# Graph attention with layernorm: finer waits in the first group, a head/tail split of the last group's value matmuls, and normalisation moved to the scalar engine

A Trainium2 kernel in raw Bass, reviewed for correctness before it was run.

## The reference

~~~python
import numpy as np
import jax
import jax.numpy as jnp
def _softmax(x, axis=-1):
    return jax.nn.softmax(x, axis=axis)
def _gelu(x):
    return jax.nn.gelu(x, approximate=True)
def _silu(x):
    return jax.nn.silu(x)
def _sigmoid(x):
    return jax.nn.sigmoid(x)
def _layernorm(x, axis=-1, eps=1e-05):
    m = jnp.mean(x, axis=axis, keepdims=True)
    v = jnp.var(x, axis=axis, keepdims=True)
    return (x - m) / jnp.sqrt(v + eps)
def _scatter_add(tgt, idx, src, axis=0):
    return tgt.at[idx].add(src)
def _segment_sum(src, seg, n):
    return jax.ops.segment_sum(src, seg, n)
kernel_name = 'mk_adj_resnorm_d1_adj_r2_537992'
def setup_inputs(seed: int=0):
    np.random.seed(seed)
    _w = jnp.asarray
    def _rec_inputs():
        import jax
        import jax.numpy as jnp
        _gk = jax.random.key(seed)
        x = -0.0002422 + 1 * jax.random.normal(jax.random.fold_in(_gk, 1), (128, 128, 512), jnp.float32)
        _a = jax.random.bernoulli(jax.random.fold_in(_gk, 2), 0.125, (128, 128, 128))
        adj = _a.astype(jnp.int32)
        return (x, adj)
    x, adj = _rec_inputs()
    def _L0_gnn_setup():
        import jax, jax.numpy as jnp
        import numpy as np
        IN_DIM = 512
        OUT_DIM = 512
        BATCH = 128
        NUM_OBJS = 100
        key = jax.random.key(seed)
        k1, k2, k3, k4, k5 = jax.random.split(key, 5)
        stdv = 1.0 / np.sqrt(OUT_DIM)
        feature = jax.random.normal(k1, (BATCH, NUM_OBJS, IN_DIM), dtype=jnp.float32)
        graph = jax.random.randint(k2, (BATCH, NUM_OBJS, NUM_OBJS), 0, 2, dtype=jnp.int32)
        weight = jax.random.uniform(k3, (IN_DIM, OUT_DIM), dtype=jnp.float32, minval=-stdv, maxval=stdv)
        wq = jax.random.uniform(k4, (IN_DIM, OUT_DIM), dtype=jnp.float32, minval=-stdv, maxval=stdv)
        wk = jax.random.uniform(k5, (IN_DIM, OUT_DIM), dtype=jnp.float32, minval=-stdv, maxval=stdv)
        return {'feature': feature, 'graph': graph, 'weight': weight, 'wq': wq, 'wk': wk}
    _L0_gnn_all = _L0_gnn_setup()
    _L0_gnn_in = {k: v for k, v in _L0_gnn_all.items() if k in ('weight', 'wq', 'wk')}
    del _L0_gnn_all
    return {'x': x, 'adj': adj, 'L0_gnn_weight': _L0_gnn_in['weight'], 'L0_gnn_wq': _L0_gnn_in['wq'], 'L0_gnn_wk': _L0_gnn_in['wk']}
def reference(x, adj, L0_gnn_weight, L0_gnn_wq, L0_gnn_wk):
    import jax
    import jax.numpy as jnp
    def _L0_gnn_ref(feature, graph, weight, wq, wk):
        import jax, jax.numpy as jnp
        import numpy as np
        IN_DIM = 512
        OUT_DIM = 512
        BATCH = 128
        NUM_OBJS = 100
        output = jnp.einsum('bni,io->bno', feature, weight)
        q = jnp.einsum('bni,io->bno', feature, wq)
        k = jnp.einsum('bni,io->bno', feature, wk)
        alpha = jnp.einsum('bno,bmo->bnm', q, k)
        alpha = jnp.maximum(alpha, 0.0) * (graph != 0).astype(alpha.dtype)
        alpha = jax.nn.softmax(alpha, axis=1)
        return jnp.einsum('bnm,bmo->bno', alpha, output)
    x = _layernorm(x + _L0_gnn_ref(x, adj, L0_gnn_weight, L0_gnn_wq, L0_gnn_wk), axis=-1)
    return x
_drawn_inputs = setup_inputs
def setup_inputs(seed=0):
    import zlib
    import numpy as np
    out = dict(_drawn_inputs(seed))
    spreads = {}
    factors = {}
    for name, (base, spread) in spreads.items():
        noise = np.random.default_rng([zlib.crc32(name.encode()), seed]).standard_normal(out[name].shape)
        drawn = base * np.exp(spread * noise) if base else spread * noise
        out[name] = jnp.asarray(drawn.astype(out[name].dtype))
    for name, factor in factors.items():
        out[name] = (out[name] * factor).astype(out[name].dtype)
    return out
~~~

## The kernel before

This version passed the check below.

~~~python
from contextlib import ExitStack
import concourse.bass as bass
from concourse import mybir
F32 = mybir.dt.float32
F32R = mybir.dt.float32r
I32 = mybir.dt.int32
ALU = mybir.AluOpType
ACT = mybir.ActivationFunctionType
AX_X = mybir.AxisListType.X
P = 128
G = 4
BANK = 512
EPS = 1e-5
def graph_attention_layernorm(nc, xt, x, adjt, w, wqt, wkt, out):
    groups, _, chunks, cols = xt.shape
    nodes = x.shape[1]
    d = x.shape[2]
    assert nodes == P and chunks * P == d == BANK and cols == G * nodes and G == chunks == 4
    assert groups % 2 == 0 and groups >= 6
    last_group = groups - 1
    half = (d + nodes) // 2
    w_tail = half - nodes
    v_from = BANK - half
    alpha_from = v_from + d
    x_g = x.rearrange("(g b) n d -> g n b d", b=G)
    out_g = out.rearrange("(g b) n d -> g n b d", b=G)
    ctx = ExitStack()
    with ctx:
        def sb(name, shape, dt=F32):
            return ctx.enter_context(nc.sbuf_tensor(name, shape, dt))
        def sem(name):
            return ctx.enter_context(nc.semaphore(name))
        w_raw = sb("w_raw", [P, chunks, d])
        wqt_raw = sb("wqt_raw", [P, chunks, d])
        wkt_raw = sb("wkt_raw", [P, chunks, d])
        m_hi = sb("m_hi", [P, chunks, d], F32R)
        m_lo = sb("m_lo", [P, chunks, d], F32R)
        w_hi = sb("w_hi", [P, chunks, half], F32R)
        w_lo = sb("w_lo", [P, chunks, half], F32R)
        wy_hi = sb("wy_hi", [P, chunks, G, half], F32R)
        wy_lo = sb("wy_lo", [P, chunks, G, half], F32R)
        xt_in = [sb(f"xt_in{s}", [P, chunks, cols]) for s in range(2)]
        xt_hi = [sb(f"xt_hi{s}", [P, chunks, cols], F32R) for s in range(2)]
        xt_lo = [sb(f"xt_lo{s}", [P, chunks, cols], F32R) for s in range(2)]
        x_in = [sb(f"x_in{s}", [P, G, d]) for s in range(2)]
        adj_in = [sb(f"adj_in{s}", [P, cols], I32) for s in range(2)]
        result = x_in
        v_hi = sb("v_hi", [P, G, d], F32R)
        v_lo = sb("v_lo", [P, G, d], F32R)
        masked = sb("masked", [P, cols])
        shifted = sb("shifted", [P, cols])
        expd = sb("expd", [P, cols])
        prob = sb("prob", [P, cols])
        p_hi = sb("p_hi", [P, cols], F32R)
        p_lo = sb("p_lo", [P, cols], F32R)
        row_max = sb("row_max", [P, G])
        row_sum = sb("row_sum", [P, G])
        row_inv = sb("row_inv", [P, G])
        stats = sb("stats", [P, G, 6])
        mean_gap, mean_sum, square_sum = sb("mean_gap", [P, G]), sb("mean_sum", [P, G]), sb("square_sum", [P, G])
        gap_term, square_term = sb("gap_term", [P, G]), sb("square_term", [P, G])
        mean = sb("mean", [P, G])
        var_eps = sb("var_eps", [P, G])
        minus_half = sb("minus_half", [P, G])
        rstd = sb("rstd", [P, G])
        wq_hi, wq_lo, wk_hi, wk_lo = v_hi, v_lo, xt_hi[1], xt_lo[1]
        pair = [ctx.enter_context(nc.psum_tensor(f"pair{i}", [P, 2 * BANK], F32)) for i in range(4)]
        bank = [pair[i // 2][:, (i % 2) * BANK:(i % 2 + 1) * BANK] for i in range(8)]
        v_of = [pair[b][:, v_from:alpha_from] for b in range(G)]
        alpha_of = [pair[b][:, alpha_from:alpha_from + nodes] for b in range(G)]
        def attended(g_is_last, b):
            return bank[b if g_is_last else 4 + b]
        wqk_loaded = [sem(f"wqk_loaded{o}") for o in range(chunks)]
        w_loaded = sem("w_loaded")
        xt_loaded = [sem(f"xt_loaded{s}") for s in range(2)]
        x_loaded = [sem(f"x_loaded{s}") for s in range(2)]
        adj_loaded = [sem(f"adj_loaded{s}") for s in range(2)]
        stored = [sem(f"stored{s}") for s in range(2)]
        m_done = sem("m_done")
        yt_done = sem("yt_done")
        v_done = sem("v_done")
        attn_done = sem("attn_done")
        wqk_hi_done = sem("wqk_hi_done")
        m_hi_done, w_hi_done = sem("m_hi_done"), sem("w_hi_done")
        xt_hi_done = sem("xt_hi_done")
        y_hi_done = sem("y_hi_done")
        v_hi_done = sem("v_hi_done")
        exp_done = sem("exp_done")
        p_hi_done = sem("p_hi_done")
        wqk_split, m_split, w_split = sem("wqk_split"), sem("m_split"), sem("w_split")
        xt_split = sem("xt_split")
        y_split = sem("y_split")
        v_split = sem("v_split")
        masked_done = sem("masked_done")
        max_done, clamp_done, shift_done = sem("max_done"), sem("clamp_done"), sem("shift_done")
        sum_done, inv_done, prob_done, p_split = (
            sem("sum_done"), sem("inv_done"), sem("prob_done"), sem("p_split"))
        residual_done = sem("residual_done")
        stats_done = sem("stats_done")
        halves_added, terms_done, var_done, normalised = (
            sem("halves_added"), sem("terms_done"), sem("var_done"), sem("normalised"))
        half_set, rstd_done = sem("half_set"), sem("rstd_done")
        softmax_parts = [(0, 3), (3, 4)]
        norm_parts = [(0, 2), (2, 3), (3, 4)]
        block = ctx.enter_context(nc.Block())
        def load_qk_weights(queue, o):
            queue.dma_start(wqt_raw[:, o, :], wqt[:, o, :]).then_inc(wqk_loaded[o], 16)
            queue.dma_start(wkt_raw[:, o, :], wkt[:, o, :]).then_inc(wqk_loaded[o], 16)
        @block.sync
        def _(sp):
            def load_xt(g, s):
                sp.dma_start(xt_in[s][:, :, :], xt[g, :, :, :]).then_inc(xt_loaded[s], 16)
            def load_adj(g, s):
                sp.dma_start(adj_in[s][:, :], adjt[g, :, :]).then_inc(adj_loaded[s], 16)
            def load_x(g, s):
                sp.dma_start(x_in[s][:, :, :], x_g[g, :, :, :]).then_inc(x_loaded[s], 16)
            def group(g, s, use, next_xt=True):
                sp.wait_ge(masked_done, (g + 1) * G)
                load_adj(g + 2, s)
                if next_xt:
                    sp.wait_ge(xt_split, (g + 2) * chunks)
                    load_xt(g + 3, 1 - s)
                sp.wait_ge(normalised, g + 1)
                sp.dma_start(out_g[g, :, :, :], result[s][:, :, :]).then_inc(stored[s], 16)
                sp.wait_ge(stored[s], use * 16)
                load_x(g + 2, s)
            for o in range(0, chunks, 2):
                load_qk_weights(sp, o)
            sp.dma_start(w_raw[:, :, :], w).then_inc(w_loaded, 16)
            load_xt(1, 1)
            load_adj(0, 0)
            load_x(0, 0)
            load_adj(1, 1)
            load_x(1, 1)
            sp.wait_ge(xt_split, chunks)
            load_xt(2, 0)
            with sp.Fori(0, groups // 2 - 2) as r:
                group(r * 2, 0, r + 1)
                group(r * 2 + 1, 1, r + 1)
            group(last_group - 3, 0, groups // 2 - 1)
            group(last_group - 2, 1, groups // 2 - 1, next_xt=False)
            sp.wait_ge(normalised, last_group)
            sp.dma_start(out_g[last_group - 1, :, :, :], result[0][:, :, :]).then_inc(stored[0], 16)
            for n, (b0, b1) in enumerate(norm_parts):
                sp.wait_ge(normalised, last_group + n + 1)
                sp.dma_start(out_g[last_group, :, b0:b1, :], result[1][:, b0:b1, :]).then_inc(stored[1], 16)
            sp.wait_ge(stored[0], groups // 2 * 16)
            sp.wait_ge(stored[1], (groups // 2 - 1 + len(norm_parts)) * 16)
        @block.tensor
        def _(pe):
            for o in range(chunks):
                pe.wait_ge(wqk_split, 2 * (o + 1))
                for i in range(chunks):
                    c = slice(i * P, (i + 1) * P)
                    terms = [(wq_hi, wk_hi), (wq_hi, wk_lo), (wq_lo, wk_hi)]
                    for n, (q, k) in enumerate(terms):
                        last = nc.tensor.matmul(bank[4 + i], q[:, o, c], k[:, o, :], start=o == n == 0,
                                                stop=o == chunks - 1 and n == len(terms) - 1)
                    if o == chunks - 1:
                        last.then_inc(m_done, 1)
            pe.wait_ge(m_split, chunks)
            def attend(b, last_one=False):
                c = slice(b * P, (b + 1) * P)
                terms = [(p_hi, v_hi), (p_hi, v_lo), (p_lo, v_hi)]
                for n, (p, v) in enumerate(terms):
                    last = nc.tensor.matmul(attended(last_one, b), p[:, c], v[:, b, :],
                                            start=n == 0, stop=n == len(terms) - 1)
                last.then_inc(attn_done, 1)
            def group(g, s, first=False):
                hi, lo = xt_hi[s], xt_lo[s]
                pe.wait_ge(xt_split, (g + 1) * chunks)
                for j in range(chunks):
                    if not first and j in (0, 2):
                        pe.wait_ge(masked_done, (g - 1) * G + j // 2 + 1)
                    c = slice(j * P, (j + 1) * P)
                    for i in range(chunks):
                        terms = [(m_hi, hi), (m_hi, lo), (m_lo, hi)]
                        for n, (m, t) in enumerate(terms):
                            last = nc.tensor.matmul(bank[j], m[:, i, c], t[:, i, :], start=i == n == 0,
                                                    stop=i == chunks - 1 and n == len(terms) - 1)
                    last.then_inc(yt_done, 1)
                if not first:
                    pe.wait_ge(p_split, g)
                    for b in range(G):
                        attend(b)
                pe.wait_ge(y_split, (g + 1) * chunks)
                if first:
                    pe.wait_ge(w_split, 2)
                for b in range(G):
                    if not first and b >= 2:
                        pe.wait_ge(residual_done, (g - 1) * G + (b - 1) * 2)
                    c = slice(b * P, (b + 1) * P)
                    for i in range(chunks):
                        terms = [(hi, w_hi, wy_hi), (hi, w_lo, wy_lo), (lo, w_hi, wy_hi)]
                        for n, (t, wn, wyn) in enumerate(terms):
                            first_term, last_term = i == n == 0, i == chunks - 1 and n == len(terms) - 1
                            nc.tensor.matmul(pair[b][:, v_from:BANK], t[:, i, c], wn[:, i, :],
                                             start=first_term, stop=last_term)
                            last = nc.tensor.matmul(pair[b][:, BANK:BANK + half], t[:, i, c], wyn[:, i, b, :],
                                                    start=first_term, stop=last_term)
                    last.then_inc(v_done, 1)
            group(0, 0, first=True)
            with pe.Fori(0, groups // 2 - 1) as r:
                group(r * 2 + 1, 1)
                group(r * 2 + 2, 0)
            group(last_group, 1)
            for n, (b0, b1) in enumerate(softmax_parts):
                pe.wait_ge(p_split, last_group + n + 1)
                for b in range(b0, b1):
                    attend(b, last_one=True)
        @block.scalar
        def _(act):
            for o in range(1, chunks, 2):
                load_qk_weights(act, o)
            act.dma_start(xt_in[0][:, :, :], xt[0, :, :, :]).then_inc(xt_loaded[0], 16)
            for o in range(chunks):
                act.wait_ge(wqk_loaded[o], 32)
                nc.scalar.copy(wq_hi[:, o, :], wqt_raw[:, o, :]).then_inc(wqk_hi_done, 1)
                nc.scalar.copy(wk_hi[:, o, :], wkt_raw[:, o, :]).then_inc(wqk_hi_done, 1)
            def split_xt(s, i):
                nc.scalar.copy(xt_hi[s][:, i, :], xt_in[s][:, i, :]).then_inc(xt_hi_done, 1)
            act.wait_ge(xt_loaded[0], 16)
            for i in range(chunks):
                split_xt(0, i)
            for i in range(chunks):
                act.wait_ge(m_done, i + 1)
                nc.scalar.copy(m_hi[:, i, :], bank[4 + i]).then_inc(m_hi_done, 1)
            act.wait_ge(w_loaded, 16)
            nc.scalar.copy(w_hi[:, :, :], w_raw[:, :, 0:half]).then_inc(w_hi_done, 1)
            for b in range(G):
                nc.scalar.copy(wy_hi[:, :, b, 0:w_tail], w_raw[:, :, half:d]).then_inc(w_hi_done, 1)
            def exponent(n, b0, b1):
                c = slice(b0 * P, b1 * P)
                act.wait_ge(shift_done, n)
                nc.scalar.activation(expd[:, c], shifted[:, c], ACT.Exp).then_inc(exp_done, 1)
            def split_p(n, b0, b1):
                c = slice(b0 * P, b1 * P)
                act.wait_ge(prob_done, n)
                nc.scalar.copy(p_hi[:, c], prob[:, c]).then_inc(p_hi_done, 1)
            def split_y(g, j):
                act.wait_ge(yt_done, g * chunks + j + 1)
                nc.scalar.copy(wy_hi[:, j, :, w_tail:half],
                               bank[j].rearrange("p (b n) -> p b n", b=G)).then_inc(y_hi_done, 1)
            def split_v(g, b):
                act.wait_ge(v_done, g * G + b + 1)
                nc.scalar.copy(v_hi[:, b, :], v_of[b]).then_inc(v_hi_done, 1)
            def group(g, s, use_next, first=False, last=False):
                if not last:
                    act.wait_ge(xt_loaded[1 - s], use_next * 16)
                    split_xt(1 - s, 0)
                    split_xt(1 - s, 1)
                split_y(g, 0)
                if not first:
                    exponent(g, 0, G)
                if not last:
                    split_xt(1 - s, 2)
                split_y(g, 1)
                if not first:
                    split_p(g, 0, G)
                if not last:
                    split_xt(1 - s, 3)
                split_y(g, 2)
                split_y(g, 3)
                for b in range(G):
                    if last and b == G - 1:
                        exponent(groups, *softmax_parts[0])
                        split_p(groups, *softmax_parts[0])
                    split_v(g, b)
            group(0, 0, 1, first=True)
            with act.Fori(0, groups // 2 - 1) as r:
                group(r * 2 + 1, 1, r + 2)
                group(r * 2 + 2, 0, r + 2)
            group(last_group, 1, 0, last=True)
            exponent(groups + 1, *softmax_parts[1])
            split_p(groups + 1, *softmax_parts[1])
        @block.vector
        def _(dve):
            def split(lo, whole, hi):
                return nc.vector.tensor_tensor(lo, whole, hi.bitcast(F32), ALU.subtract)
            def split_xt(g, s, i):
                dve.wait_ge(xt_hi_done, g * chunks + i + 1)
                split(xt_lo[s][:, i, :], xt_in[s][:, i, :], xt_hi[s][:, i, :]).then_inc(xt_split, 1)
            for o in range(chunks):
                for n, (lo, whole, hi) in enumerate([(wq_lo, wqt_raw, wq_hi), (wk_lo, wkt_raw, wk_hi)]):
                    dve.wait_ge(wqk_hi_done, 2 * o + n + 1)
                    split(lo[:, o, :], whole[:, o, :], hi[:, o, :]).then_inc(wqk_split, 1)
            for i in range(chunks):
                split_xt(0, 0, i)
            for i in range(chunks):
                dve.wait_ge(m_hi_done, i + 1)
                split(m_lo[:, i, :], bank[4 + i], m_hi[:, i, :]).then_inc(m_split, 1)
            dve.wait_ge(w_hi_done, 1)
            split(w_lo[:, :, :], w_raw[:, :, 0:half], w_hi[:, :, :]).then_inc(w_split, 1)
            for b in range(G):
                dve.wait_ge(w_hi_done, b + 2)
                last_split = split(wy_lo[:, :, b, 0:w_tail], w_raw[:, :, half:d], wy_hi[:, :, b, 0:w_tail])
            last_split.then_inc(w_split, 1)
            def split_y(g, j):
                dve.wait_ge(y_hi_done, g * chunks + j + 1)
                split(wy_lo[:, j, :, w_tail:half], bank[j].rearrange("p (b n) -> p b n", b=G),
                      wy_hi[:, j, :, w_tail:half]).then_inc(y_split, 1)
            def split_v_and_mask(g, s, b):
                dve.wait_ge(v_hi_done, g * G + b + 1)
                split(v_lo[:, b, :], v_of[b], v_hi[:, b, :]).then_inc(v_split, 1)
                c = slice(b * P, (b + 1) * P)
                nc.vector.scalar_tensor_tensor(out=masked[:, c], in0=adj_in[s][:, c], scalar=0.0,
                                               in1=alpha_of[b], op0=ALU.not_equal,
                                               op1=ALU.mult).then_inc(masked_done, 1)
            def by_batch(t, b0, b1):
                return t[:, b0 * P:b1 * P].rearrange("p (b n) -> p b n", b=b1 - b0)
            def over_n(t, b0, b1):
                return t[:, b0:b1].unsqueeze(2).to_broadcast([P, b1 - b0, nodes])
            def shift(n, masked_by, b0, b1):
                dve.wait_ge(masked_done, masked_by)
                nc.vector.reduce_max(row_max[:, b0:b1], by_batch(masked, b0, b1), AX_X).then_inc(max_done, 1)
                dve.wait_ge(max_done, n)
                nc.vector.tensor_scalar(row_max[:, b0:b1], row_max[:, b0:b1], 0.0, None,
                                        ALU.max).then_inc(clamp_done, 1)
                dve.wait_ge(clamp_done, n)
                nc.vector.scalar_tensor_tensor(out=by_batch(shifted, b0, b1), in0=by_batch(masked, b0, b1),
                                               scalar=0.0, in1=over_n(row_max, b0, b1), op0=ALU.max,
                                               op1=ALU.subtract).then_inc(shift_done, 1)
            def divide(n, b0, b1):
                dve.wait_ge(exp_done, n)
                nc.vector.reduce_sum(row_sum[:, b0:b1], by_batch(expd, b0, b1), AX_X).then_inc(sum_done, 1)
                dve.wait_ge(sum_done, n)
                nc.vector.reciprocal(row_inv[:, b0:b1], row_sum[:, b0:b1]).then_inc(inv_done, 1)
                dve.wait_ge(inv_done, n)
                nc.vector.tensor_tensor(by_batch(prob, b0, b1), by_batch(expd, b0, b1),
                                        over_n(row_inv, b0, b1), ALU.mult).then_inc(prob_done, 1)
            def split_p(n, b0, b1):
                c = slice(b0 * P, b1 * P)
                dve.wait_ge(p_hi_done, n)
                split(p_lo[:, c], prob[:, c], p_hi[:, c]).then_inc(p_split, 1)
            def residual(g, s, b, last_one):
                dve.wait_ge(attn_done, g * G + b + 1)
                nc.vector.tensor_tensor(x_in[s][:, b, :], attended(last_one, b), x_in[s][:, b, :],
                                        ALU.add).then_inc(residual_done, 1)
            def statistics(g, s, b):
                dve.wait_ge(residual_done, g * G + b + 1)
                nc.vector.bn_stats(stats[:, b, :], x_in[s][:, b, :]).then_inc(stats_done, 1)
            def moments(g, n, s, b0, b1, last_one=False):
                residual(g, s, b0, last_one)
                for b in range(b0 + 1, b1):
                    residual(g, s, b, last_one)
                    statistics(g, s, b - 1)
                statistics(g, s, b1 - 1)
                c = slice(b0, b1)
                mean_even, mean_odd = stats[:, c, 1], stats[:, c, 4]
                dve.wait_ge(stats_done, g * G + b1)
                nc.vector.tensor_tensor(mean_gap[:, c], mean_even, mean_odd, ALU.subtract)
                nc.vector.tensor_tensor(mean_sum[:, c], mean_even, mean_odd, ALU.add)
                nc.vector.tensor_tensor(square_sum[:, c], stats[:, c, 2], stats[:, c, 5],
                                        ALU.add).then_inc(halves_added, 1)
                dve.wait_ge(halves_added, n)
                nc.vector.scalar_tensor_tensor(out=gap_term[:, c], in0=mean_gap[:, c], scalar=0.25,
                                               in1=mean_gap[:, c], op0=ALU.mult, op1=ALU.mult)
                nc.vector.tensor_scalar(mean[:, c], mean_sum[:, c], 0.5, None, ALU.mult)
                nc.vector.tensor_scalar(square_term[:, c], square_sum[:, c], 1.0 / d, EPS, ALU.mult,
                                        ALU.add).then_inc(terms_done, 1)
                dve.wait_ge(terms_done, n)
                nc.vector.tensor_tensor(var_eps[:, c], square_term[:, c], gap_term[:, c],
                                        ALU.add).then_inc(var_done, 1)
            def normalise(n, s, b0, b1):
                dve.wait_ge(rstd_done, n)
                for b in range(b0, b1):
                    last = nc.vector.tensor_scalar(result[s][:, b, :], x_in[s][:, b, :],
                                                   mean[:, b:b + 1], rstd[:, b:b + 1],
                                                   ALU.subtract, ALU.mult)
                last.then_inc(normalised, 1)
            def group(g, s, use, first=False, last=False):
                use_before = use if s == 1 else use - 1
                if not first:
                    split_v_and_mask(g - 1, 1 - s, G - 1)
                    shift(g, g * G, 0, G)
                split_y(g, 0)
                if not first:
                    divide(g, 0, G)
                split_y(g, 1)
                if not first:
                    split_p(g, 0, G)
                split_y(g, 2)
                if not last:
                    split_xt(g + 1, 1 - s, 0)
                    split_xt(g + 1, 1 - s, 1)
                split_y(g, 3)
                if not first:
                    dve.wait_ge(x_loaded[1 - s], use_before * 16)
                    moments(g - 1, g, 1 - s, 0, G)
                dve.wait_ge(adj_loaded[s], use * 16)
                split_v_and_mask(g, s, 0)
                if not last:
                    split_xt(g + 1, 1 - s, 2)
                    split_xt(g + 1, 1 - s, 3)
                if not first:
                    normalise(g, 1 - s, 0, G)
                split_v_and_mask(g, s, 1)
                split_v_and_mask(g, s, 2)
            group(0, 0, 1, first=True)
            with dve.Fori(0, groups // 2 - 1) as r:
                group(r * 2 + 1, 1, r + 1)
                group(r * 2 + 2, 0, r + 2)
            group(last_group, 1, groups // 2, last=True)
            for n, part in enumerate(softmax_parts):
                if n == 1:
                    split_v_and_mask(last_group, 1, G - 1)
                shift(groups + n, last_group * G + part[1], *part)
                divide(groups + n, *part)
                split_p(groups + n, *part)
            dve.wait_ge(x_loaded[1], groups // 2 * 16)
            for n, part in enumerate(norm_parts):
                moments(last_group, groups + n, 1, *part, last_one=True)
                normalise(groups + n, 1, *part)
        @block.gpsimd
        def _(pool):
            nc.gpsimd.memset(minus_half[:, :], -0.5).then_inc(half_set, 1)
            pool.wait_ge(half_set, 1)
            def root(n, b0, b1):
                c = slice(b0, b1)
                pool.wait_ge(var_done, n)
                nc.gpsimd.tensor_tensor(rstd[:, c], var_eps[:, c], minus_half[:, c], ALU.pow).then_inc(rstd_done, 1)
            with pool.Fori(0, groups - 1) as g:
                root(g + 1, 0, G)
            for n, part in enumerate(norm_parts):
                root(groups + n, *part)
def kernel(x, adj, L0_gnn_weight, L0_gnn_wq, L0_gnn_wk):
    import numpy as np
    import concourse.bacc as bacc
    from concourse.bass_utils import run_bass_kernel_spmd
    x, adj = np.asarray(x), np.asarray(adj)
    batch, nodes, d = x.shape
    groups, chunks = batch // G, d // P
    def rows_in_chunks(m):
        m = np.asarray(m)
        return np.ascontiguousarray(m.reshape(chunks, P, m.shape[1]).transpose(1, 0, 2))
    arrays = {
        "xt": np.ascontiguousarray(x.reshape(groups, G, nodes, chunks, P).transpose(0, 4, 3, 1, 2)
                                   ).reshape(groups, P, chunks, G * nodes),
        "x": np.ascontiguousarray(x),
        "adjt": np.ascontiguousarray(adj.reshape(groups, G, nodes, nodes).transpose(0, 3, 1, 2)
                                     ).reshape(groups, nodes, G * nodes),
        "w": rows_in_chunks(L0_gnn_weight),
        "wqt": rows_in_chunks(np.asarray(L0_gnn_wq).T),
        "wkt": rows_in_chunks(np.asarray(L0_gnn_wk).T),
    }
    nc = bacc.Bacc("TRN2", target_bir_lowering=False, num_devices=1)
    args = {k: nc.dram_tensor(f"in_{k}", a.shape, mybir.dt.from_np(a.dtype), kind="ExternalInput").ap()
            for k, a in arrays.items()}
    out = nc.dram_tensor("out_y", x.shape, F32, kind="ExternalOutput").ap()
    graph_attention_layernorm(nc, **args, out=out)
    r = run_bass_kernel_spmd(nc, [{f"in_{k}": a for k, a in arrays.items()}], core_ids=[0])
    return r.results[0]["out_y"]
~~~

## The change

The change shortens the start and the end of the pipeline and takes load off the vector engine. Normalisation becomes a ScalarE Identity activation with `scale=rstd` and `bias=offset`, where GpSimd computes `offset` as minus the mean times rstd. In the first group the tensor engine starts on each chunk as soon as that chunk is split. In the last group it computes the tails (attention scores and the last value columns) first, so that softmax overlaps the value heads. Each chunk's query and key weight loads are now split over the two DMA queues, and an early dummy Exp is issued on the scalar engine.

~~~diff
--- before.py
+++ after.py
@@ -58,12 +58,14 @@
         row_inv = sb("row_inv", [P, G])
         stats = sb("stats", [P, G, 6])
         mean_gap, mean_sum, square_sum = sb("mean_gap", [P, G]), sb("mean_sum", [P, G]), sb("square_sum", [P, G])
         gap_term, square_term = sb("gap_term", [P, G]), sb("square_term", [P, G])
-        mean = sb("mean", [P, G])
+        minus_mean = sb("minus_mean", [P, G])
         var_eps = sb("var_eps", [P, G])
         minus_half = sb("minus_half", [P, G])
         rstd = sb("rstd", [P, G])
+        offset = sb("offset", [P, G])
+        ignored = sb("ignored", [P, G])
         wq_hi, wq_lo, wk_hi, wk_lo = v_hi, v_lo, xt_hi[1], xt_lo[1]
         pair = [ctx.enter_context(nc.psum_tensor(f"pair{i}", [P, 2 * BANK], F32)) for i in range(4)]
         bank = [pair[i // 2][:, (i % 2) * BANK:(i % 2 + 1) * BANK] for i in range(8)]
         v_of = [pair[b][:, v_from:alpha_from] for b in range(G)]
@@ -78,35 +80,35 @@
         stored = [sem(f"stored{s}") for s in range(2)]
         m_done = sem("m_done")
         yt_done = sem("yt_done")
         v_done = sem("v_done")
+        v_head_done = sem("v_head_done")
         attn_done = sem("attn_done")
         wqk_hi_done = sem("wqk_hi_done")
         m_hi_done, w_hi_done = sem("m_hi_done"), sem("w_hi_done")
         xt_hi_done = sem("xt_hi_done")
         y_hi_done = sem("y_hi_done")
         v_hi_done = sem("v_hi_done")
+        v_head_hi_done = sem("v_head_hi_done")
         exp_done = sem("exp_done")
         p_hi_done = sem("p_hi_done")
+        normalised = sem("normalised")
         wqk_split, m_split, w_split = sem("wqk_split"), sem("m_split"), sem("w_split")
         xt_split = sem("xt_split")
         y_split = sem("y_split")
         v_split = sem("v_split")
+        v_head_split = sem("v_head_split")
         masked_done = sem("masked_done")
         max_done, clamp_done, shift_done = sem("max_done"), sem("clamp_done"), sem("shift_done")
         sum_done, inv_done, prob_done, p_split = (
             sem("sum_done"), sem("inv_done"), sem("prob_done"), sem("p_split"))
         residual_done = sem("residual_done")
         stats_done = sem("stats_done")
-        halves_added, terms_done, var_done, normalised = (
-            sem("halves_added"), sem("terms_done"), sem("var_done"), sem("normalised"))
-        half_set, rstd_done = sem("half_set"), sem("rstd_done")
-        softmax_parts = [(0, 3), (3, 4)]
+        halves_added, terms_done, var_done = sem("halves_added"), sem("terms_done"), sem("var_done")
+        half_set, rstd_done, offset_done = sem("half_set"), sem("rstd_done"), sem("offset_done")
+        softmax_parts = [(0, 2), (2, 4)]
         norm_parts = [(0, 2), (2, 3), (3, 4)]
         block = ctx.enter_context(nc.Block())
-        def load_qk_weights(queue, o):
-            queue.dma_start(wqt_raw[:, o, :], wqt[:, o, :]).then_inc(wqk_loaded[o], 16)
-            queue.dma_start(wkt_raw[:, o, :], wkt[:, o, :]).then_inc(wqk_loaded[o], 16)
         @block.sync
         def _(sp):
             def load_xt(g, s):
                 sp.dma_start(xt_in[s][:, :, :], xt[g, :, :, :]).then_inc(xt_loaded[s], 16)
@@ -123,10 +125,10 @@
                 sp.wait_ge(normalised, g + 1)
                 sp.dma_start(out_g[g, :, :, :], result[s][:, :, :]).then_inc(stored[s], 16)
                 sp.wait_ge(stored[s], use * 16)
                 load_x(g + 2, s)
-            for o in range(0, chunks, 2):
-                load_qk_weights(sp, o)
+            for o in range(chunks):
+                sp.dma_start(wqt_raw[:, o, :], wqt[:, o, :]).then_inc(wqk_loaded[o], 16)
             sp.dma_start(w_raw[:, :, :], w).then_inc(w_loaded, 16)
             load_xt(1, 1)
             load_adj(0, 0)
             load_x(0, 0)
@@ -157,24 +159,25 @@
                         last = nc.tensor.matmul(bank[4 + i], q[:, o, c], k[:, o, :], start=o == n == 0,
                                                 stop=o == chunks - 1 and n == len(terms) - 1)
                     if o == chunks - 1:
                         last.then_inc(m_done, 1)
-            pe.wait_ge(m_split, chunks)
             def attend(b, last_one=False):
                 c = slice(b * P, (b + 1) * P)
                 terms = [(p_hi, v_hi), (p_hi, v_lo), (p_lo, v_hi)]
                 for n, (p, v) in enumerate(terms):
                     last = nc.tensor.matmul(attended(last_one, b), p[:, c], v[:, b, :],
                                             start=n == 0, stop=n == len(terms) - 1)
                 last.then_inc(attn_done, 1)
-            def group(g, s, first=False):
+            def group(g, s, first=False, last_one=False):
                 hi, lo = xt_hi[s], xt_lo[s]
                 pe.wait_ge(xt_split, (g + 1) * chunks)
                 for j in range(chunks):
                     if not first and j in (0, 2):
                         pe.wait_ge(masked_done, (g - 1) * G + j // 2 + 1)
                     c = slice(j * P, (j + 1) * P)
                     for i in range(chunks):
+                        if first and j == 0:
+                            pe.wait_ge(m_split, i + 1)
                         terms = [(m_hi, hi), (m_hi, lo), (m_lo, hi)]
                         for n, (m, t) in enumerate(terms):
                             last = nc.tensor.matmul(bank[j], m[:, i, c], t[:, i, :], start=i == n == 0,
                                                     stop=i == chunks - 1 and n == len(terms) - 1)
@@ -182,38 +185,59 @@
                 if not first:
                     pe.wait_ge(p_split, g)
                     for b in range(G):
                         attend(b)
-                pe.wait_ge(y_split, (g + 1) * chunks)
+                def head(b, i):
+                    return (pair[b][:, v_from:BANK],
+                            [(hi, w_hi[:, i, :]), (hi, w_lo[:, i, :]), (lo, w_hi[:, i, :])])
+                def tail(b, i):
+                    return (pair[b][:, BANK:BANK + half],
+                            [(hi, wy_hi[:, i, b, :]), (hi, wy_lo[:, i, b, :]), (lo, wy_hi[:, i, b, :])])
+                def multiply(b, halves):
+                    for i in range(chunks):
+                        if first and b == 0:
+                            pe.wait_ge(y_split, i + 1)
+                        for n in range(3):
+                            for columns in halves:
+                                to, terms = columns(b, i)
+                                t, wy = terms[n]
+                                last = nc.tensor.matmul(to, t[:, i, b * P:(b + 1) * P], wy, start=i == n == 0,
+                                                        stop=i == chunks - 1 and n == 2)
+                    return last
                 if first:
                     pe.wait_ge(w_split, 2)
+                else:
+                    pe.wait_ge(y_split, (g + 1) * chunks)
                 for b in range(G):
                     if not first and b >= 2:
                         pe.wait_ge(residual_done, (g - 1) * G + (b - 1) * 2)
-                    c = slice(b * P, (b + 1) * P)
-                    for i in range(chunks):
-                        terms = [(hi, w_hi, wy_hi), (hi, w_lo, wy_lo), (lo, w_hi, wy_hi)]
-                        for n, (t, wn, wyn) in enumerate(terms):
-                            first_term, last_term = i == n == 0, i == chunks - 1 and n == len(terms) - 1
-                            nc.tensor.matmul(pair[b][:, v_from:BANK], t[:, i, c], wn[:, i, :],
-                                             start=first_term, stop=last_term)
-                            last = nc.tensor.matmul(pair[b][:, BANK:BANK + half], t[:, i, c], wyn[:, i, b, :],
-                                                    start=first_term, stop=last_term)
-                    last.then_inc(v_done, 1)
+                    multiply(b, [tail] if last_one else [head, tail]).then_inc(v_done, 1)
+                if last_one:
+                    for b in range(G + 1):
+                        if b < G:
+                            multiply(b, [head]).then_inc(v_head_done, 1)
+                        if b >= 1:
+                            n = [b0 <= b - 1 < b1 for b0, b1 in softmax_parts].index(True)
+                            pe.wait_ge(p_split, last_group + n + 1)
+                            pe.wait_ge(v_head_split, b)
+                            attend(b - 1, last_one=True)
+            group(0, 0, first=True)
+            with pe.Fori(0, groups // 2 - 1) as r:
+                group(r * 2 + 1, 1)
+                group(r * 2 + 2, 0)
+            group(last_group, 1, last_one=True)
             group(0, 0, first=True)
             with pe.Fori(0, groups // 2 - 1) as r:
                 group(r * 2 + 1, 1)
                 group(r * 2 + 2, 0)
             group(last_group, 1)
-            for n, (b0, b1) in enumerate(softmax_parts):
-                pe.wait_ge(p_split, last_group + n + 1)
-                for b in range(b0, b1):
-                    attend(b, last_one=True)
         @block.scalar
         def _(act):
-            for o in range(1, chunks, 2):
-                load_qk_weights(act, o)
+            for o in range(chunks):
+                act.dma_start(wkt_raw[:, o, :], wkt[:, o, :]).then_inc(wqk_loaded[o], 16)
             act.dma_start(xt_in[0][:, :, :], xt[0, :, :, :]).then_inc(xt_loaded[0], 16)
+            act.wait_ge(half_set, 1)
+            nc.scalar.activation(ignored[:, :], minus_half[:, :], ACT.Exp)
             for o in range(chunks):
                 act.wait_ge(wqk_loaded[o], 32)
                 nc.scalar.copy(wq_hi[:, o, :], wqt_raw[:, o, :]).then_inc(wqk_hi_done, 1)
                 nc.scalar.copy(wk_hi[:, o, :], wkt_raw[:, o, :]).then_inc(wqk_hi_done, 1)
@@ -243,8 +267,21 @@
                                bank[j].rearrange("p (b n) -> p b n", b=G)).then_inc(y_hi_done, 1)
             def split_v(g, b):
                 act.wait_ge(v_done, g * G + b + 1)
                 nc.scalar.copy(v_hi[:, b, :], v_of[b]).then_inc(v_hi_done, 1)
+            def split_v_tail(g, b):
+                act.wait_ge(v_done, g * G + b + 1)
+                nc.scalar.copy(v_hi[:, b, half:d], pair[b][:, BANK:BANK + w_tail]).then_inc(v_hi_done, 1)
+            def split_v_head(b):
+                act.wait_ge(v_head_done, b + 1)
+                nc.scalar.copy(v_hi[:, b, 0:half], pair[b][:, v_from:BANK]).then_inc(v_head_hi_done, 1)
+            def normalise(n, s, b0, b1, ends=True):
+                act.wait_ge(offset_done, n)
+                for b in range(b0, b1):
+                    last = nc.scalar.activation(result[s][:, b, :], x_in[s][:, b, :], ACT.Identity,
+                                                bias=offset[:, b:b + 1], scale=rstd[:, b:b + 1])
+                if ends:
+                    last.then_inc(normalised, 1)
             def group(g, s, use_next, first=False, last=False):
                 if not last:
                     act.wait_ge(xt_loaded[1 - s], use_next * 16)
                     split_xt(1 - s, 0)
@@ -260,20 +297,38 @@
                 if not last:
                     split_xt(1 - s, 3)
                 split_y(g, 2)
                 split_y(g, 3)
-                for b in range(G):
-                    if last and b == G - 1:
-                        exponent(groups, *softmax_parts[0])
-                        split_p(groups, *softmax_parts[0])
-                    split_v(g, b)
+                if last:
+                    return
+                split_v(g, 0)
+                if not first:
+                    normalise(g, 1 - s, 0, 2, ends=False)
+                split_v(g, 1)
+                if not first:
+                    normalise(g, 1 - s, 2, G)
+                split_v(g, 2)
+                split_v(g, 3)
             group(0, 0, 1, first=True)
             with act.Fori(0, groups // 2 - 1) as r:
                 group(r * 2 + 1, 1, r + 2)
                 group(r * 2 + 2, 0, r + 2)
             group(last_group, 1, 0, last=True)
+            for b in range(3):
+                split_v_tail(last_group, b)
+            exponent(groups, *softmax_parts[0])
+            split_v_tail(last_group, 3)
+            normalise(last_group, 0, 0, 2, ends=False)
+            split_p(groups, *softmax_parts[0])
+            split_v_head(0)
             exponent(groups + 1, *softmax_parts[1])
+            split_v_head(1)
             split_p(groups + 1, *softmax_parts[1])
+            normalise(last_group, 0, 2, G)
+            split_v_head(2)
+            split_v_head(3)
+            for n, part in enumerate(norm_parts):
+                normalise(groups + n, 1, *part)
         @block.vector
         def _(dve):
             def split(lo, whole, hi):
                 return nc.vector.tensor_tensor(lo, whole, hi.bitcast(F32), ALU.subtract)
@@ -301,12 +356,21 @@
                       wy_hi[:, j, :, w_tail:half]).then_inc(y_split, 1)
             def split_v_and_mask(g, s, b):
                 dve.wait_ge(v_hi_done, g * G + b + 1)
                 split(v_lo[:, b, :], v_of[b], v_hi[:, b, :]).then_inc(v_split, 1)
+                mask(s, b)
+            def mask(s, b):
                 c = slice(b * P, (b + 1) * P)
                 nc.vector.scalar_tensor_tensor(out=masked[:, c], in0=adj_in[s][:, c], scalar=0.0,
                                                in1=alpha_of[b], op0=ALU.not_equal,
                                                op1=ALU.mult).then_inc(masked_done, 1)
+            def split_v_tail_and_mask(b):
+                dve.wait_ge(v_hi_done, last_group * G + b + 1)
+                split(v_lo[:, b, half:d], pair[b][:, BANK:BANK + w_tail], v_hi[:, b, half:d]).then_inc(v_split, 1)
+                mask(1, b)
+            def split_v_head(b):
+                dve.wait_ge(v_head_hi_done, b + 1)
+                split(v_lo[:, b, 0:half], pair[b][:, v_from:BANK], v_hi[:, b, 0:half]).then_inc(v_head_split, 1)
             def by_batch(t, b0, b1):
                 return t[:, b0 * P:b1 * P].rearrange("p (b n) -> p b n", b=b1 - b0)
             def over_n(t, b0, b1):
                 return t[:, b0:b1].unsqueeze(2).to_broadcast([P, b1 - b0, nodes])
@@ -354,21 +418,14 @@
                                         ALU.add).then_inc(halves_added, 1)
                 dve.wait_ge(halves_added, n)
                 nc.vector.scalar_tensor_tensor(out=gap_term[:, c], in0=mean_gap[:, c], scalar=0.25,
                                                in1=mean_gap[:, c], op0=ALU.mult, op1=ALU.mult)
-                nc.vector.tensor_scalar(mean[:, c], mean_sum[:, c], 0.5, None, ALU.mult)
+                nc.vector.tensor_scalar(minus_mean[:, c], mean_sum[:, c], -0.5, None, ALU.mult)
                 nc.vector.tensor_scalar(square_term[:, c], square_sum[:, c], 1.0 / d, EPS, ALU.mult,
                                         ALU.add).then_inc(terms_done, 1)
                 dve.wait_ge(terms_done, n)
                 nc.vector.tensor_tensor(var_eps[:, c], square_term[:, c], gap_term[:, c],
                                         ALU.add).then_inc(var_done, 1)
-            def normalise(n, s, b0, b1):
-                dve.wait_ge(rstd_done, n)
-                for b in range(b0, b1):
-                    last = nc.vector.tensor_scalar(result[s][:, b, :], x_in[s][:, b, :],
-                                                   mean[:, b:b + 1], rstd[:, b:b + 1],
-                                                   ALU.subtract, ALU.mult)
-                last.then_inc(normalised, 1)
             def group(g, s, use, first=False, last=False):
                 use_before = use if s == 1 else use - 1
                 if not first:
                     split_v_and_mask(g - 1, 1 - s, G - 1)
@@ -387,39 +444,49 @@
                 if not first:
                     dve.wait_ge(x_loaded[1 - s], use_before * 16)
                     moments(g - 1, g, 1 - s, 0, G)
                 dve.wait_ge(adj_loaded[s], use * 16)
+                if last:
+                    return
                 split_v_and_mask(g, s, 0)
-                if not last:
-                    split_xt(g + 1, 1 - s, 2)
-                    split_xt(g + 1, 1 - s, 3)
-                if not first:
-                    normalise(g, 1 - s, 0, G)
+                split_xt(g + 1, 1 - s, 2)
+                split_xt(g + 1, 1 - s, 3)
                 split_v_and_mask(g, s, 1)
                 split_v_and_mask(g, s, 2)
             group(0, 0, 1, first=True)
             with dve.Fori(0, groups // 2 - 1) as r:
                 group(r * 2 + 1, 1, r + 1)
                 group(r * 2 + 2, 0, r + 2)
             group(last_group, 1, groups // 2, last=True)
-            for n, part in enumerate(softmax_parts):
-                if n == 1:
-                    split_v_and_mask(last_group, 1, G - 1)
-                shift(groups + n, last_group * G + part[1], *part)
-                divide(groups + n, *part)
-                split_p(groups + n, *part)
+            first_softmax, second_softmax = softmax_parts
+            split_v_tail_and_mask(0)
+            split_v_tail_and_mask(1)
+            shift(groups, last_group * G + 2, *first_softmax)
+            split_v_tail_and_mask(2)
+            divide(groups, *first_softmax)
+            split_v_tail_and_mask(3)
+            shift(groups + 1, groups * G, *second_softmax)
+            split_p(groups, *first_softmax)
+            split_v_head(0)
+            divide(groups + 1, *second_softmax)
+            split_v_head(1)
+            split_p(groups + 1, *second_softmax)
+            split_v_head(2)
             dve.wait_ge(x_loaded[1], groups // 2 * 16)
             for n, part in enumerate(norm_parts):
                 moments(last_group, groups + n, 1, *part, last_one=True)
-                normalise(groups + n, 1, *part)
+                if n == 0:
+                    split_v_head(3)
         @block.gpsimd
         def _(pool):
             nc.gpsimd.memset(minus_half[:, :], -0.5).then_inc(half_set, 1)
             pool.wait_ge(half_set, 1)
             def root(n, b0, b1):
                 c = slice(b0, b1)
                 pool.wait_ge(var_done, n)
                 nc.gpsimd.tensor_tensor(rstd[:, c], var_eps[:, c], minus_half[:, c], ALU.pow).then_inc(rstd_done, 1)
+                pool.wait_ge(rstd_done, n)
+                nc.gpsimd.tensor_tensor(offset[:, c], minus_mean[:, c], rstd[:, c], ALU.mult).then_inc(offset_done, 1)
             with pool.Fori(0, groups - 1) as g:
                 root(g + 1, 0, G)
             for n, part in enumerate(norm_parts):
                 root(groups + n, *part)
~~~

## The check

The check is the build for the chip, then a run in the instruction-level simulator with its race detector on. The run must end, and the outputs must be finite and agree with the reference within bounds. The ways it can end:

A. it passes
B. a data race: two accesses to the same memory (SBUF, PSUM or DRAM) that nothing orders, a PSUM bank conflict among them
C. a semaphore race: a wait that different increments can meet, or an increment or clear that is not ordered with a wait and can change what the wait sees
D. deadlock or hang: instructions wait on each other for ever, whether the build finds the cycle, the simulator stops, or the run times out
E. NaN or inf turns up in an output or on the way
F. wrong values: finite, but they differ from the reference by more than the check allows
G. a read of memory that was never written or still holds another tile's data, or an access out of bounds
H. the build refuses the kernel: no space, an operand or instruction that the hardware rules do not allow, or a check of the builder such as low-precision accumulation
I. the chip stops the program with an error

## The review, before the run

Constants: groups = 32, half = 320, w_tail = 192, v_from = 192. `pair[b]` is banks 2b and 2b+1, and `bank[j]` is half of `pair[j // 2]`. So `head(0)` writes bank 0, columns 192:512, and `tail(0)` writes bank 1, columns 0:320.

**First group, PE against ACT and DVE on bank 1 (least trust).**
- In group 0 the Y chunks j = 0..3 sit in banks 0..3. ACT copies each in `split_y` and DVE then subtracts from the same bank, adding one to `y_split` per chunk.
- The old code waited for all four before any value matmul. The new code has `if first and b == 0: pe.wait_ge(y_split, i + 1)` inside the chunk loop.
- At i = 0 only `y_split >= 1` holds, so only bank 0 has been consumed. PE then issues `tail(0, 0)` with `start=True` into bank 1, which still holds Y chunk 1.
- ACT's `split_y(0, 1)` comes after `split_xt(1, 2)`, and DVE's follows that. Both need bank 1 after `y_split` reaches 1, and nothing makes PE wait for them.
- `w_split >= 2` does not help, because DVE finishes it before any `split_y`.
- The per-chunk wait is enough for the operands `wy_hi[:, i]` and `wy_lo[:, i]`, but not for the output bank. The first tail needs `y_split >= 2`. This is an unordered write against reads in one bank, and Y chunk 1 would also be damaged.
- For b = 1 all four splits have been waited for, so banks 2 and 3 are safe.

**PE program issued twice.**
- After `group(last_group, 1, last_one=True)` the old sequence `group(0, 0, first=True)` … `group(last_group, 1)` is still there.
- Every semaphore it waits on is already high enough, so it does not block.
- It rewrites banks 0..3, where the last `attend` results lie. DVE's `residual(2)` and `residual(3)` read banks 2 and 3 after `attn_done` 127 and 128, and no wait holds the second pass back.
- `residual(0)` and `residual(1)` are ordered, because `split_v_head(3)` follows them on DVE and `attend(3)` waits for `v_head_split` 4.
- This is a second, later race of the same kind. Its extra increments follow all the needed ones in PE order, so no wait is met early.

**Checked and sound.**
- Last group, first pass: `attend(0)` into bank 0 waits for `v_head_split` 1. `attend(1)` into bank 1 follows masks 0 and 1 through `p_split` 32. `attend(2)` and `attend(3)` have the matching waits.
- `p_split` is 31 after the groups, then 32 and 33, as `last_group + n + 1` asks.
- `masked_done` is 124, then 126 and 128, matching both shifts.
- `normalised`: 30 from ACT's groups, 31 for group 30, then 32 to 34 for the parts. SP's waits match.
- `offset_done`: 31 from the Pool loop, then 32 to 34.
- DVE no longer waits on `rstd_done`. Reuse of `minus_mean`, `var_eps`, `rstd` and `offset` is still ordered: ACT waits `offset_done`, then increments `v_hi_done` in `split_v(g, 1)` and `split_v(g, 2)`, and DVE waits for those before the next moments. At the end, `p_hi_done` 32 and `v_head_hi_done` 3 do the same job.
- `wqk_loaded[o]` gets 16 from each of two queues and is waited at 32, so both must land.
- Per-chunk `m_split` waits: the outputs are banks 0..3 while M is read from banks 4..7, and all four waits pass during j = 0.
- ACT and DVE tail order: following `shift`, `exponent`, `divide`, the heads and `moments` finds no cycle.
- Numerics: (x − mean)·rstd becomes x·rstd + (−mean·rstd), which is well within tolerance. SBUF grows by only a few small `[P, G]` tiles.

Chances: A 2%, B 91%, C 1%, D 1%, E 0.5%, F 2%, G 1%, H 1%, I 0.5%.

Forecast: B

## The result

The version failed with a data race.

~~~text
PsumBankConflict: PSUM bank conflict (core 0): PE WRITE(pair0) and the earlier Activation READ(pair0) both use PSUM bank 1, partitions 0-31, and nothing orders them: the earlier instruction is Activation instruction #32 and engine PE is only synchronized with Activation instructions through #30. Two engines may not access one 2048-byte PSUM bank within the same 32-partition quadrant at the same time, reads included and whether or not their bytes overlap (here partitions 0-127 on Activation and 0-127 on PE): the bank is one single-ported RAM per partition and the hardware does not arbitrate. On trn2 the NEFF runs to completion and NRT reports TRAINIUM_NC_ERROR_TYPE_PSUM_COLLISION (NRT_EXEC_COMPLETED_WITH_ERR, code 1004), a colliding read can return corrupted data and a colliding Activation or DVE write is mostly dropped; measured for every pairing of a PE write, an Activation read or write and a DVE read or write in one block, clean across quadrants and across banks. Order the two with a semaphore wait, or put them on different banks. (neuron-cc's scheduler fences such pairs, in a pass concourse does not run; Tile serializes the accesses to each PSUM bank.)
Prior Instruction I-1636 : ACT TensorCopy wait:S[yt_done]>=2 out=[dt.float32r@wy_hi_set+1472:[[5120, 128], [320, 4], [1, 128]]] in=[dt.float32@pair0_set+512:[[1024, 128], [1, 512]]]  update:S[y_hi_done]++1
Current Instruction I-269 :  PE Matmult out=[dt.float32@pair0_set+512:[[1024, 128], [1, 320]]] in=[dt.float32r@wy_hi_set:[[5120, 128], [1, 320]], dt.float32r@xt_hi0_set:[[2048, 128], [1, 128]]] start_tensor_calc=True stop_tensor_calc=False tile_size=(128, 128) tile_position=(0, 0) 
~~~

## The repair

A later version passed the same check. Against the failing version:

~~~diff
--- before.py
+++ after.py
@@ -195,7 +195,7 @@
                 def multiply(b, halves):
                     for i in range(chunks):
                         if first and b == 0:
-                            pe.wait_ge(y_split, i + 1)
+                            pe.wait_ge(y_split, max(i + 1, 2))
                         for n in range(3):
                             for columns in halves:
                                 to, terms = columns(b, i)
@@ -225,11 +225,6 @@
                 group(r * 2 + 1, 1)
                 group(r * 2 + 2, 0)
             group(last_group, 1, last_one=True)
-            group(0, 0, first=True)
-            with pe.Fori(0, groups // 2 - 1) as r:
-                group(r * 2 + 1, 1)
-                group(r * 2 + 2, 0)
-            group(last_group, 1)
         @block.scalar
         def _(act):
             for o in range(chunks):
~~~

## Which parts matter

Each of these was run through the same check:

- only the part of the repair at lines 198 to 198 (from `pe.wait_ge(y_split, i + 1)`) of the failing version: failed with a data race ("PsumBankConflict: PSUM bank conflict (core 0): PE WRITE(pair1) and the earlier DVE READ(pair1) both use PSUM bank 2, partitions 0-31, and nothing orders them: the earlier instruction is DVE instruction #1241 and engine PE is only synchronized with DVE instructions through #1240. Two engines may not access one 2048-byte PSUM bank within the same 32-partition quadrant at the same time, reads included and whether or not their bytes overlap (here partitions 0-127 on DVE and 0-127 on PE): the bank is one single-ported RAM per partition and the hardware does n")
- only the part of the repair at lines 228 to 232 (from `group(0, 0, first=True)`) of the failing version: failed with a data race, as before

## Why

**The first fault.** With `half` = 320, `w_tail` = 192 and `v_from` = 192, `head(0, i)` writes bank 0 from column 192. `tail(0, i)` writes `pair[0][:, BANK:BANK + half]`, which is columns 0 to 319 of bank 1. During group 0, bank 1 also holds Y chunk 1, because `bank[1]` is the second half of `pair[0]`.

The earlier version waited with `pe.wait_ge(y_split, (g + 1) * chunks)`, so all four Y chunks had been consumed before any value matmul. The change put `pe.wait_ge(y_split, i + 1)` inside the chunk loop. That wait covers the operands of chunk i. At i = 0 it needs only `y_split` 1, yet the first tail matmul already overwrites bank 1.

The message shows this pair:
- The Activation copy has `wait:S[yt_done]>=2`, reads `pair0_set+512` and writes `wy_hi_set+1472`. Since 1472 = 1 × 4 × 320 + 192, this is `split_y(0, 1)`.
- The PE matmul writes 320 columns at `pair0_set+512` with `start_tensor_calc=True` and takes `wy_hi_set` at offset 0. This is the first term of `tail(0, 0)`.

The instruction numbers agree. If the five DMA starts on ACT are counted, they are followed by one dummy Exp, eight weight copies, four `split_xt`, four M copies, five W copies and two more `split_xt`. That makes `split_y(0, 0)` number 30. `split_xt(1, 2)` is then 31 and `split_y(0, 1)` is 32. PE reaches ACT through DVE's first `y_split` increment, which waited for the first `y_hi_done`, so it is synchronized through 30 only.

**The second fault.** The old group sequence stands a second time after `group(last_group, 1, last_one=True)`. Its Y matmuls write banks 0 to 3, where the last `attend` results lie.

With only line 198 repaired, the check failed on bank 2, with DVE instruction #1241 reading while PE was synchronized through #1240. PE's last wait on DVE before the second pass that needed anything new is `v_head_split` 4, met by `split_v_head(3)`. The next DVE instruction in code order is the residual of batch 2, which reads `bank[2]`. PE's next write to that bank is Y chunk 2 of the repeated `group(0, 0, first=True)`. The printed message is cut before the two instructions, so this identification rests on code order.

**The repair.** `max(i + 1, 2)` makes the first tail wait until DVE has finished `split_y(0, 1)`. That instruction itself waited for ACT's copy through `y_hi_done`, so both readers of bank 1 are done. Batch 1 and later write banks 2 and up only after i = 3 has waited for 4. This is a real ordering, so it cures the fault rather than silencing the check.

Removing lines 228 to 232 removes the stray writes altogether. Each part alone still fails, so both are needed. The repair contains no other lines, and the rest of the change stands in the version that passed.

**Not settled.** Wrong values from either race were not seen: each failing run printed here reports a conflict, not a comparison of outputs.

## On a chip

It can fail there: the Trainium skill's page "PSUM — Partial Sum Buffer" states that a TensorE write overlapping a ScalarE or VectorE read in one bank and quadrant raises the collision error, with status 1004, and that colliding reads mostly return wrong data. By the code, a write that merely lands before the read also spoils Y chunk 1 in the first fault, or the last attention results in the second. Whether the accesses would meet in time on a given run is not shown.

## The review in hindsight

The forecast was right and the cause was the one reported. The deciding step was to ask what the finer wait protects: "The per-chunk wait is enough for the operands `wy_hi[:, i]` and `wy_lo[:, i]`, but not for the output bank." Mapping `tail(0, 0)` to bank 1 and Y chunk 1 to the same bank gave the exact pair of instructions. The conclusion "The first tail needs `y_split >= 2`" is the wait that the repair installs.

The review also found the repeated PE sequence and worked out that banks 2 and 3 were exposed, while banks 0 and 1 were ordered by `split_v_head(3)`. The run with only line 198 repaired then failed on bank 2, against a DVE read one instruction past the last synchronized one. No real flaw in the review shows up in these runs.

## What to carry to other kernels

When one coarse wait is split into per-chunk waits, list everything the coarse wait was ordering: the operands read, and also the last reads and writes of the bank being written. Work out for the first trip which PSUM bank the output lands in and what that bank still holds, since PSUM conflicts count by bank and quadrant, not by overlapping bytes. After restructuring an engine's program, read it to its end for leftover sequences: waits on semaphores that are already high do not hold a repeated pass back.
